# A change to a kernel

A Trainium2 kernel in Tile. Each change is traced through the code before it is run; then its result is given, and at the end why.

## The reference

~~~python
import numpy as np
import jax
import jax.numpy as jnp
def _softmax(x, axis=-1):
    return jax.nn.softmax(x, axis=axis)
def _gelu(x):
    return jax.nn.gelu(x, approximate=True)
def _silu(x):
    return jax.nn.silu(x)
def _sigmoid(x):
    return jax.nn.sigmoid(x)
def _layernorm(x, axis=-1, eps=1e-5):
    m = jnp.mean(x, axis=axis, keepdims=True)
    v = jnp.var(x, axis=axis, keepdims=True)
    return (x - m) / jnp.sqrt(v + eps)
def _scatter_add(tgt, idx, src, axis=0):
    return tgt.at[idx].add(src)
def _segment_sum(src, seg, n):
    return jax.ops.segment_sum(src, seg, n)
kernel_name = 'mk_adj_preln_d2_adj_128_7e5ce6'
def setup_inputs(seed: int = 0):
    np.random.seed(seed)
    _w = jnp.asarray
    def _rec_inputs():
        import jax
        import jax.numpy as jnp
        _gk = jax.random.key(seed)
        x = -0.000929 + 1 * jax.random.normal(jax.random.fold_in(_gk, 1), (3327, 128), jnp.float32)
        _w = (1.0 + jnp.arange(3327, dtype=jnp.float32)) ** -0.5
        _w = _w / _w.mean()
        _pij = jnp.clip(0.00120228 * _w[:, None] * _w[None, :], 0.0, 1.0)
        _a = jax.random.uniform(jax.random.fold_in(_gk, 2), (3327, 3327)) < _pij
        _a = jnp.logical_or(_a, jnp.eye(3327, dtype=bool))
        _af = _a.astype(jnp.float32)
        _af = _af * jax.random.uniform(jax.random.fold_in(_gk, 3), (3327, 3327), jnp.float32, 0.05, 1)
        adj = _af
        return x, adj
    x, adj = _rec_inputs()
    def _L0_gnn_setup():
        import jax, jax.numpy as jnp
        import numpy as np
        N = 8192
        F = 128
        key = jax.random.key(seed)
        k1, k2, k3 = jax.random.split(key, 3)
        x = jax.random.normal(k1, (N, F), dtype=jnp.float32)
        adj = jax.random.uniform(k2, (N, N), dtype=jnp.float32)
        limit = float(np.sqrt(6.0 / (F + F)))
        weight = jax.random.uniform(k3, (F, F), dtype=jnp.float32, minval=-limit, maxval=limit)
        return {'x': x, 'adj': adj, 'weight': weight}
    _L0_gnn_all = _L0_gnn_setup()
    _L0_gnn_in = {k: v for k, v in _L0_gnn_all.items() if k in ('weight', )}
    del _L0_gnn_all
    def _L1_gnn_setup():
        import jax, jax.numpy as jnp
        import numpy as np
        N = 1024
        D = 128
        H = 8
        key = jax.random.key(seed)
        ks = jax.random.split(key, 7)
        s = (D * H) ** (-0.5)
        return {'x': jax.random.normal(ks[0], (N, D), dtype=jnp.float32), 'spatial_encoding': jax.random.normal(ks[1], (N, N), dtype=jnp.float32), 'edge_encoding': jax.random.normal(ks[2], (N, N), dtype=jnp.float32), 'Wq': jax.random.normal(ks[3], (D * H, D), dtype=jnp.float32) * s, 'Wk': jax.random.normal(ks[4], (D * H, D), dtype=jnp.float32) * s, 'Wv': jax.random.normal(ks[5], (D * H, D), dtype=jnp.float32) * s, 'Wo': jax.random.normal(ks[6], (D, D * H), dtype=jnp.float32) * s}
    _L1_gnn_all = _L1_gnn_setup()
    _L1_gnn_in = {k: v for k, v in _L1_gnn_all.items() if k in ('Wq', 'Wk', 'Wv', 'Wo', )}
    del _L1_gnn_all
    return {
        "x": x,
        "adj": adj,
        "L0_gnn_weight": _L0_gnn_in["weight"],
        "L1_gnn_Wq": _L1_gnn_in["Wq"],
        "L1_gnn_Wk": _L1_gnn_in["Wk"],
        "L1_gnn_Wv": _L1_gnn_in["Wv"],
        "L1_gnn_Wo": _L1_gnn_in["Wo"],
    }
def reference(x, adj, L0_gnn_weight, L1_gnn_Wq, L1_gnn_Wk, L1_gnn_Wv, L1_gnn_Wo):
    import jax
    import jax.numpy as jnp
    def _L0_gnn_ref(x, adj, weight):
        import jax, jax.numpy as jnp
        import numpy as np
        N = 8192
        F = 128
        n = adj.shape[0]
        adj_hat = adj + jnp.eye(n, dtype=adj.dtype)
        deg = jnp.sum(adj_hat, axis=1)
        d_inv_sqrt = (deg + 1e-08) ** (-0.5)
        support = d_inv_sqrt[:, None] * adj_hat * d_inv_sqrt[None, :]
        out = jnp.matmul(jnp.matmul(support, x), weight)
        return jax.nn.relu(out)
    def _L1_gnn_ref(x, spatial_encoding, edge_encoding, Wq, Wk, Wv, Wo):
        import jax, jax.numpy as jnp
        import numpy as np
        N = 1024
        D = 128
        H = 8
        n, d = x.shape
        h = Wq.shape[0] // d
        scale = d ** (-0.5)
        q = (x @ Wq.T).reshape(d, n, h)
        k = (x @ Wk.T).reshape(d, n, h)
        v = (x @ Wv.T).reshape(d, n, h)
        a = jnp.einsum('dnh,dmh->dnm', q, k) * scale
        a = a + spatial_encoding + edge_encoding
        a = jax.nn.softmax(a, axis=2)
        out = jnp.einsum('dnm,dmh->dnh', a, v)
        out = out.reshape(n, h * d)
        return out @ Wo.T
    h = jnp.maximum(_layernorm(x, axis=-1), 0.0)
    x = x + _L0_gnn_ref(h, adj, L0_gnn_weight)
    h = jnp.maximum(_layernorm(x, axis=-1), 0.0)
    x = x + _L1_gnn_ref(h, adj, adj, L1_gnn_Wq, L1_gnn_Wk, L1_gnn_Wv, L1_gnn_Wo)
    return x
_drawn_inputs = setup_inputs
def setup_inputs(seed=0):
    import zlib
    import numpy as np
    out = dict(_drawn_inputs(seed))
    spreads = {}
    factors = {'L1_gnn_Wq': 8.0, 'L1_gnn_Wk': 8.0, 'L1_gnn_Wv': 6.345, 'L1_gnn_Wo': 8.0}
    for name, (base, spread) in spreads.items():
        noise = np.random.default_rng([zlib.crc32(name.encode()), seed]).standard_normal(out[name].shape)
        drawn = base * np.exp(spread * noise) if base else spread * noise
        out[name] = jnp.asarray(drawn.astype(out[name].dtype))
    for name, factor in factors.items():
        out[name] = (out[name] * factor).astype(out[name].dtype)
    return out
~~~

## The kernel

This version passes the check below.

~~~python
from contextlib import ExitStack
from functools import partial
import concourse.bass as bass
import concourse.tile as tile
from concourse import mybir
from concourse._compat import with_exitstack
from concourse.masks import make_identity
F32 = mybir.dt.float32
F32R = mybir.dt.float32r
U32 = mybir.dt.uint32
AF = mybir.ActivationFunctionType
ALU = mybir.AluOpType
AX = mybir.AxisListType
PSUM = bass.MemoryType.PSUM
DRAM = bass.MemoryType.DRAM
P = 128
N = 3327
D = 128
H = 8
E = D * H
NT = (N + P - 1) // P
MJ = NT
W = 512
MP = MJ * P
JH = MJ // 2
KQ = MP // 8
GH = 8
C = 16
U = 16
LATE = 6
SEGMENTS = [0, *(4 * k * k for k in range(2, 29)), N]
NS = len(SEGMENTS) - 1
SLOTS = [135, 27, *[20] * 4, *[15] * 6, *[13] * (NT - 12)]
FIRST_SLOT = [sum(SLOTS[:t]) for t in range(NT + 1)]
MODERATE = 20.0
NO_EDGE = -1.0e30
X = H + 2
R = 32
LOWEST = -3.0e38
LN_EPS = 1e-5
DEG_EPS = 1e-8
class Later:
    def __init__(self):
        self.now, self.steps, self.n = 0, [], 0
    def __call__(self, tiles, step):
        self.n += 1
        self.steps.append((self.now + tiles, self.n, step))
    def run(self, upto):
        while found := sorted(x for x in self.steps if x[0] <= upto):
            self.steps.remove(found[0])
            found[0][2]()
    def tile_done(self):
        self.run(self.now)
        self.now += 1
    def rest(self):
        self.run(float("inf"))
def rows_of(t: int) -> int:
    return min(P, N - t * P)
@with_exitstack
def kernel_body(
    ctx: ExitStack,
    tc: tile.TileContext,
    x: bass.AP,
    adj: bass.AP,
    adj_t: bass.AP,
    w0: bass.AP,
    wq_t: bass.AP,
    wk_t: bass.AP,
    wv_t: bass.AP,
    wo_t: bass.AP,
    out: bass.AP,
):
    nc = tc.nc
    const = ctx.enter_context(tc.tile_pool(name="const", bufs=1))
    dram = ctx.enter_context(tc.tile_pool(name="dram", bufs=1, space=DRAM))
    ident = const.tile([P, P], F32, name="ident")
    make_identity(nc, ident)
    eps = const.tile([P, 1], F32, name="eps")
    nc.gpsimd.memset(eps, LN_EPS)
    q_d = dram.tile([D, N * H], F32, name="q_d")
    k_d = dram.tile([D, N * H], F32, name="k_d")
    v_d = dram.tile([D + 4, N * H], F32, name="v_d")
    o_d = dram.tile([D, N, H], F32, name="o_d")
    x1_d = dram.tile([N, D], F32, name="x1_d")
    qt_d = dram.tile([(D + 3) * C, MP], F32, name="qt_d")
    kt_d = dram.tile([(D + 3) * C, MP], F32, name="kt_d")
    zeros_d = dram.tile([2, W], F32, name="zeros_d")
    kn_d = dram.tile([N, E], F32, name="kn_d")
    vn_d = dram.tile([N, E + P], F32, name="vn_d")
    edges_d = dram.tile([N, D + 3, X], F32, name="edges_d")
    few = const.tile([1, 1], mybir.dt.int32, name="few")
    edge_adj = const.tile([P, FIRST_SLOT[-1]], F32, name="edge_adj")
    edge_col = const.tile([P, FIRST_SLOT[-1]], mybir.dt.int32, name="edge_col")
    nc.vector.memset(edge_adj, 0.0)
    def layernorm_relu(pool, h, xt, r):
        stats = pool.tile([P, nc.vector.BN_STATS_DIM], F32, tag="ln_stats", name="ln_stats")
        nc.vector.bn_stats(stats[:r], xt)
        mv = pool.tile([P, nc.vector.BN_AGGR_DIM], F32, tag="ln_mv", name="ln_mv")
        nc.vector.bn_aggr(mv[:r], stats[:r])
        rstd = pool.tile([P, 1], F32, tag="ln_rstd", name="ln_rstd")
        nc.scalar.activation(rstd[:r], mv[:r, 1:2], AF.Sqrt, bias=eps[:r])
        nc.vector.reciprocal(rstd[:r], rstd[:r])
        shift = pool.tile([P, 1], F32, tag="ln_shift", name="ln_shift")
        nc.vector.tensor_scalar(
            shift[:r], mv[:r, 0:1], rstd[:r], -1.0, ALU.mult, ALU.mult
        )
        nc.scalar.activation(h, xt, AF.Relu, bias=shift[:r], scale=rstd[:r])
    def find_edges(pool, t, a, r, unfit, whole, places):
        rounds = 2 if t == 0 else 1
        n = rounds * NS * 8
        value = pool.tile([P, 2, NS, 8], F32, tag="value", name="value")
        at = pool.tile([P, 2, NS, 8], U32, tag="at", name="at")
        for i in range(rounds):
            for k in range(NS):
                segment = a[:r, SEGMENTS[k] : SEGMENTS[k + 1]]
                nc.vector.max(out=value[:r, i, k, :], in_=segment)
                nc.vector.max_index(
                    out=at[:r, i, k, :], in_max=value[:r, i, k, :], in_values=segment
                )
                if i < rounds - 1:
                    nc.vector.match_replace(
                        out=segment, in_to_replace=value[:r, i, k, :], in_values=segment,
                        imm_value=0.0,
                    )
        column = pool.tile([P, 2 * NS * 8], F32, tag="column", name="column")
        nc.vector.tensor_copy(
            column[:r, :n], at[:r, :rounds].rearrange("p i k x -> p (i k x)")
        )
        nc.vector.tensor_tensor(
            column[:r, :n], column[:r, :n],
            whole[:r, :rounds].rearrange("p i k x -> p (i k x)"), ALU.add,
        )
        missed = pool.tile([P, 2], F32, tag="missed", name="missed")
        nc.vector.memset(missed, 0.0)
        nc.vector.tensor_reduce(
            missed[:r, 0:1], value[:r, rounds - 1, :, 7], AX.X, ALU.max
        )
        slots, s0 = SLOTS[t], FIRST_SLOT[t]
        turns = slots // 8 + 1
        top = pool.tile([P, 8 * turns], F32, tag=f"top{turns}", name="top")
        top_at = pool.tile([P, 8 * turns], U32, tag=f"top_at{turns}", name="top_at")
        listed = value[:r, :rounds].rearrange("p i k x -> p (i k x)")
        for i in range(turns):
            eight = slice(8 * i, 8 * i + 8)
            nc.vector.max(out=top[:r, eight], in_=listed)
            nc.vector.max_index(out=top_at[:r, eight], in_max=top[:r, eight], in_values=listed)
            nc.vector.match_replace(
                out=listed, in_to_replace=top[:r, eight], in_values=listed, imm_value=0.0
            )
        nc.vector.tensor_copy(missed[:r, 1:2], top[:r, slots : slots + 1])
        nc.vector.tensor_reduce(unfit[:r, 2, t : t + 1], missed[:r], AX.X, ALU.max)
        nc.vector.tensor_copy(edge_adj[:r, s0 : s0 + slots], top[:r, :slots])
        place = pool.tile([P, 8 * turns], F32, tag=f"place{turns}", name="place")
        nc.vector.tensor_copy(place[:r], top_at[:r])
        of = pool.tile([P, 8 * turns], F32, tag=f"of{turns}", name="of")
        if r < P:
            nc.vector.memset(of, 0.0)
        hit = pool.tile([P, 2 * NS * 8], F32, tag="hit", name="hit")
        for i in range(slots):
            nc.vector.scalar_tensor_tensor(
                hit[:r, :n], places[:r, :n], place[:r, i : i + 1], column[:r, :n],
                op0=ALU.is_equal, op1=ALU.mult, accum_out=of[:r, i : i + 1],
            )
        none = pool.tile([P, 8 * turns], F32, tag=f"none{turns}", name="none")
        nc.vector.memset(none, 8192.0)
        nc.vector.tensor_scalar(
            none[:r], top[:r], 0.0, 8192.0, ALU.is_le, ALU.mult
        )
        nc.vector.tensor_tensor(
            edge_col[:, s0 : s0 + slots], of[:, :slots], none[:, :slots], ALU.add
        )
    with (
        tc.tile_pool(name="l0", bufs=1) as l0,
        tc.tile_pool(name="small", bufs=4) as small,
    ):
        dis = l0.tile([P, NT], F32, name="dis")
        unfit = l0.tile([P, 3, NT], F32, name="unfit")
        nc.vector.memset(unfit, 0.0)
        minus_moderate = l0.tile([P, 1], F32, name="minus_moderate")
        nc.vector.memset(minus_moderate, -MODERATE)
        whole = l0.tile([P, 2, NS, 8], F32, name="whole")
        for k in range(NS):
            nc.vector.memset(whole[:, :, k, :], float(SEGMENTS[k]))
        places_i = l0.tile([P, 2 * NS * 8], mybir.dt.int32, name="places_i")
        nc.gpsimd.iota(places_i, [[1, 2 * NS * 8]], base=0, channel_multiplier=0)
        places = l0.tile([P, 2 * NS * 8], F32, name="places")
        nc.vector.tensor_copy(places, places_i)
        hs = l0.tile([P, NT, D], F32, name="hs")
        x_sb = l0.tile([P, NT, D], F32, name="x_sb")
        w0_sb = l0.tile([D, D], F32, name="w0_sb")
        nc.scalar.dma_start(out=w0_sb, in_=w0)
        wqkv = l0.tile([D, 3, E], F32, name="wqkv")
        for i, w in enumerate((wq_t, wk_t, wv_t)):
            nc.scalar.dma_start(out=wqkv[:, i, :], in_=w)
        full = (NT - 1) * P
        nc.scalar.dma_start(
            out=x_sb[:, : NT - 1, :], in_=x[:full, :].rearrange("(t p) f -> p t f", p=P)
        )
        nc.scalar.dma_start(out=x_sb[: N - full, NT - 1, :], in_=x[full:, :])
        with (
            tc.tile_pool(name="adj_rows", bufs=4) as adj_rows,
            tc.tile_pool(name="junk", bufs=1) as junk,
            tc.tile_pool(name="found", bufs=2) as found,
        ):
            for t in range(NT):
                r = rows_of(t)
                a = adj_rows.tile([P, N], F32, tag="a", name="a")
                nc.sync.dma_start(out=a[:r], in_=adj[t * P : t * P + r, :])
                deg = small.tile([P, 1], F32, tag="deg", name="deg")
                by = junk.tile([P, N], F32, tag="by", name="by")
                nc.scalar.activation(by[:r], a[:r], AF.Copy, accum_out=deg[:r])
                nc.scalar.activation(
                    by[:r], a[:r], AF.Relu, bias=minus_moderate[:r],
                    accum_out=unfit[:r, 0, t : t + 1],
                )
                nc.scalar.activation(
                    by[:r], a[:r], AF.Relu, scale=-1.0, accum_out=unfit[:r, 1, t : t + 1]
                )
                find_edges(found, t, a, r, unfit, whole, places)
                nc.vector.tensor_scalar(
                    deg[:r], deg[:r], 1.0, DEG_EPS, ALU.add, ALU.add
                )
                nc.scalar.activation(deg[:r], deg[:r], AF.Sqrt)
                nc.vector.reciprocal(dis[:r, t : t + 1], deg[:r])
                h = small.tile([P, D], F32, tag="h", name="h")
                layernorm_relu(small, h[:r], x_sb[:r, t, :], r)
                nc.vector.tensor_scalar_mul(hs[:r, t, :], h[:r], dis[:r, t : t + 1])
        with (
            tc.tile_pool(name="adj_cols", bufs=2) as adj_cols,
            tc.tile_pool(name="work", bufs=2) as work,
            tc.tile_pool(name="ps_agg", bufs=2, space=PSUM) as ps_agg,
            tc.tile_pool(name="ps_z", bufs=2, space=PSUM) as ps_z,
            tc.tile_pool(name="ps_tr", bufs=2, space=PSUM) as ps_tr,
            tc.tile_pool(name="ps_qkv", bufs=2, space=PSUM) as ps_qkv,
        ):
            ps = ps_tr.tile([D, P], F32, tag="tr", name="tr_unfit")
            peak = small.tile([P, 1], F32, tag="deg", name="peak")
            nc.vector.tensor_reduce(peak, unfit, AX.XY, ALU.max)
            nc.tensor.transpose(ps[:1, :], peak, ident)
            nc.vector.tensor_reduce(peak[:1], ps[:1, :], AX.X, ALU.max)
            nc.vector.tensor_scalar(few, peak[:1], 0.0, None, ALU.is_le)
            for n0 in range(0, N, W):
                w = min(W, N - n0)
                at = adj_cols.tile([P, NT, W], F32, tag="at", name="at")
                for t0 in range(0, NT - 1, 5):
                    nc.sync.dma_start(
                        out=at[:, t0 : t0 + 5, :w],
                        in_=adj_t[t0 * P : (t0 + 5) * P, n0 : n0 + w].rearrange(
                            "(t p) n -> p t n", p=P
                        ),
                    )
                nc.sync.dma_start(
                    out=at[: N - full, NT - 1, :w], in_=adj_t[full:, n0 : n0 + w]
                )
                agg = ps_agg.tile([D, W], F32, tag="agg", name="agg")
                for t in range(NT):
                    r = rows_of(t)
                    nc.tensor.matmul(
                        agg[:, :w], hs[:r, t, :], at[:r, t, :w],
                        start=(t == 0), stop=(t == NT - 1),
                    )
                    if t == 0:
                        for c0 in range(0, w, P):
                            own = (n0 + c0) // P
                            ro = rows_of(own)
                            nc.tensor.matmul(
                                agg[:, c0 : c0 + ro], hs[:ro, own, :], ident[:ro, :ro],
                                start=False, stop=False,
                            )
                agg_sb = work.tile([D, W], F32, tag="agg_sb", name="agg_sb")
                nc.vector.tensor_copy(agg_sb[:, :w], agg[:, :w])
                for c0 in range(0, w, P):
                    t = (n0 + c0) // P
                    r = rows_of(t)
                    z = ps_z.tile([P, D], F32, tag="z", name="z")
                    nc.tensor.matmul(
                        z[:r], agg_sb[:, c0 : c0 + r], w0_sb, start=True, stop=True
                    )
                    y = work.tile([P, D], F32, tag="y", name="y")
                    nc.scalar.activation(y[:r], z[:r], AF.Relu, scale=dis[:r, t : t + 1])
                    x1 = work.tile([P, D], F32, tag="x1", name="x1")
                    nc.vector.tensor_add(x1[:r], y[:r], x_sb[:r, t, :])
                    nc.scalar.dma_start(out=x1_d[t * P : t * P + r, :], in_=x1[:r])
                    h = work.tile([P, D], F32, tag="h1", name="h1")
                    layernorm_relu(small, h[:r], x1[:r], r)
                    tr = ps_tr.tile([D, P], F32, tag="tr", name="tr")
                    nc.tensor.transpose(tr[:, :r], h[:r], ident[:r, :r])
                    ht = work.tile([D, P], F32, tag="ht", name="ht")
                    nc.scalar.copy(ht[:, :r], tr[:, :r])
                    qkv = work.tile([P, 3, E], F32, tag="qkv", name="qkv")
                    for i, dst in enumerate((q_d, k_d, v_d)):
                        for e0 in range(0, E, 512):
                            ps = ps_qkv.tile([P, 512], F32, tag="ps", name="ps")
                            nc.tensor.matmul(
                                ps[:r], ht[:, :r], wqkv[:, i, e0 : e0 + 512],
                                start=True, stop=True,
                            )
                            to = qkv[:r, i, e0 : e0 + 512]
                            if i == 0:
                                nc.scalar.mul(to, ps[:r], 0.5 * D**-0.5)
                            elif i == 1:
                                nc.vector.tensor_copy(to, ps[:r])
                            else:
                                nc.any.tensor_copy(to, ps[:r])
                        flat = dst[:D].rearrange("a b -> (a b)").rearrange("(r c) -> r c", c=E)
                        nc.sync.dma_start(
                            out=flat[t * P : t * P + r, :], in_=qkv[:r, i, :]
                        )
    def load_heads(eng, nat, src, d, n):
        by_row = src.rearrange("s (m h) -> s m h", h=H)[d : d + n, :, :]
        first = by_row[:, : (P - 1) * MJ, :].rearrange("s (p j) h -> p s j h", j=MJ)
        eng.dma_start(
            out=nat[:112].rearrange("p s j h -> p s (j h)"),
            in_=first[:112].rearrange("p s j h -> p s (j h)"),
        )
        rest = by_row[:, 112 * MJ :, :]
        eng.dma_start(
            out=nat[112 : P - 1].rearrange("p s j h -> p s (j h)"),
            in_=rest[:, : 15 * MJ, :].rearrange("s (p j) h -> p s (j h)", j=MJ),
        )
        eng.dma_start(
            out=nat[P - 1 :, :, : MJ - 1, :].rearrange("p s j h -> p s (j h)"),
            in_=rest[:, 15 * MJ :, :].rearrange("s (p j) h -> p s (j h)", p=1),
        )
    with (
        tc.tile_pool(name="prep", bufs=2) as prep,
        tc.tile_pool(name="ps_prep", bufs=6, space=PSUM) as ps_prep,
    ):
        none = prep.tile([P, MP], F32, tag="none", name="none")
        nc.vector.memset(none, 0.0)
        for dst in (qt_d, kt_d):
            nc.scalar.dma_start(out=dst[D * C :, :], in_=none[: 3 * C, :])
        nc.scalar.dma_start(out=zeros_d, in_=none[:2, :W])
        nc.scalar.dma_start(
            out=v_d[D:].rearrange("d (a x) -> (d a) x", a=24),
            in_=none[:96, : N * H // 24],
        )
        for g in range(D // GH):
            for which, src, dst in (("q", q_d, qt_d), ("k", k_d, kt_d)):
                nat = prep.tile([P, GH, MJ, H], F32, tag="nat", name="nat")
                nc.gpsimd.memset(nat[96:P, :, MJ - 1, :], 0.0)
                load_heads(nc.sync, nat, src, g * GH, GH)
                pad = prep.tile([P, MJ, GH, C], F32R, tag="pad", name="pad")
                pad_s = pad.rearrange("p j s h -> p s j h")
                nc.gpsimd.tensor_copy(pad_s[:, :, :, :H], nat)
                nc.vector.tensor_tensor(
                    pad_s[:, :, :, H:], nat, pad_s.bitcast(F32)[:, :, :, :H], ALU.subtract
                )
                heads_t = prep.tile([P, MP], F32R, tag="heads_t", name="heads_t")
                by_tile = heads_t.rearrange("k (p j) -> k j p", j=MJ)
                for j0 in range(0, MJ, 4):
                    nj = min(4, MJ - j0)
                    ps = ps_prep.tile([P, 4, P], F32, tag="ps", name="ps")
                    for j in range(nj):
                        nc.tensor.transpose(
                            ps[:, j, :],
                            pad.bitcast(F32)[:, j0 + j, :, :].rearrange("p s x -> p (s x)"),
                            ident,
                        )
                    if (j0 // 4) % 2:
                        nc.scalar.copy(by_tile[:, j0 : j0 + nj, :], ps[:, :nj, :])
                    else:
                        nc.vector.tensor_copy(by_tile[:, j0 : j0 + nj, :], ps[:, :nj, :])
                if which == "k":
                    last = heads_t[:, N - 1 : N].bitcast(F32)
                    nc.vector.tensor_copy(heads_t[:, N:], last)
                nc.scalar.dma_start(
                    out=dst[g * P : (g + 1) * P, :], in_=heads_t.bitcast(F32)
                )
    def over_edges():
        with (
            tc.tile_pool(name="ps_turn", bufs=2, space=PSUM) as ps_turn,
            tc.tile_pool(name="ps_sum", bufs=1, space=PSUM) as ps_sum,
            ExitStack() as pools,
        ):
            def turned(by_head, src, n0, w, out):
                xs = by_head.tile([P, w * H], F32, tag=f"xs{w}", name="xs")
                nc.sync.dma_start(out=xs, in_=src[:D, n0 * H : (n0 + w) * H])
                xs = xs.rearrange("d (n h) -> d h n", h=H)
                for i in range((w + P - 1) // P):
                    r = min(P, w - i * P)
                    ps = ps_turn.tile([P, H, P], F32, tag="ps", name="ps_turn")
                    for h in range(H):
                        nc.tensor.transpose(ps[:r, h, :], xs[:, h, i * P : i * P + r], ident)
                    to = out(i).rearrange("p (h d) -> p h d", h=H)
                    nc.scalar.copy(to[:r, : H // 2], ps[:r, : H // 2])
                    nc.vector.tensor_copy(to[:r, H // 2 :], ps[:r, H // 2 :])
            with (
                tc.tile_pool(name="by_head", bufs=2) as by_head,
                tc.tile_pool(name="by_node", bufs=6) as by_node,
            ):
                for src, dst, more in ((k_d, kn_d, 0), (v_d, vn_d, P)):
                    for n0 in range(0, N, W):
                        w = min(W, N - n0)
                        rows = []
                        def row(i):
                            rows.append(
                                by_node.tile([P, E + more], F32, tag=f"row{more}", name="row")
                            )
                            if more:
                                nc.gpsimd.memset(rows[-1][:, E:], 1.0)
                            return rows[-1][:, :E]
                        turned(by_head, src, n0, w, row)
                        for i, x in enumerate(rows):
                            r = min(P, w - i * P)
                            nc.scalar.dma_start(
                                out=dst[n0 + i * P : n0 + i * P + r, :], in_=x[:r]
                            )
            gathered = pools.enter_context(tc.tile_pool(name="gathered", bufs=1))
            first = pools.enter_context(tc.tile_pool(name="first", bufs=1))
            edge = pools.enter_context(tc.tile_pool(name="edge", bufs=2))
            kgs = [gathered.tile([P, E], F32, name=f"kg{b}") for b in range(4)]
            vgs = [gathered.tile([P, E + P], F32, name=f"vg{b}") for b in range(4)]
            for tile_ in kgs + vgs:
                nc.gpsimd.memset(tile_, 0.0)
            turn = 0
            for t in range(NT):
                r, slots, s0 = rows_of(t), SLOTS[t], FIRST_SLOT[t]
                a = edge_adj[:, s0 : s0 + slots]
                factor = edge.tile([P, SLOTS[0]], F32, tag="factor", name="factor")
                bias = edge.tile([P, SLOTS[0]], F32, tag="bias", name="bias")
                nc.scalar.activation(factor[:, :slots], a, AF.Exp, scale=-2.0)
                nc.vector.tensor_scalar(
                    factor[:, :slots], factor[:, :slots], -1.0, 1.0, ALU.mult, ALU.add
                )
                nc.vector.tensor_scalar(
                    bias[:, :slots], a, 0.0, NO_EDGE, ALU.is_le, ALU.mult
                )
                nc.vector.tensor_tensor(bias[:, :slots], bias[:, :slots], a, ALU.add)
                qn = edge.tile([P, E], F32, tag="qn", name="qn")
                if r < P:
                    nc.gpsimd.memset(qn, 0.0)
                turned(edge, q_d, t * P, r, lambda i: qn)
                pool = first if t == 0 else edge
                scores = pool.tile(
                    [P, SLOTS[0] if t == 0 else SLOTS[1], D], F32,
                    tag=f"scores{t == 0}", name="scores",
                )
                def gather(buffers, table, s):
                    to = buffers[turn % len(buffers)]
                    nc.gpsimd.indirect_dma_start(
                        to, None, table[:, :],
                        bass.IndirectOffsetOnAxis(
                            edge_col[:, s0 + s : s0 + s + 1].bitcast(U32), 0
                        ),
                        bounds_check=N - 1, oob_is_err=False,
                    )
                    return to
                for s in range(slots):
                    kg = gather(kgs, kn_d, s)
                    turn += 1
                    product = edge.tile([P, E], F32, tag="product", name="product")
                    nc.vector.tensor_tensor(product, kg, qn, ALU.mult)
                    nc.vector.tensor_reduce(
                        scores[:, s, :], product.rearrange("p (h d) -> p d h", h=H),
                        AX.X, ALU.add,
                    )
                    nc.scalar.activation(
                        scores[:, s, :], scores[:, s, :], AF.Identity, bias=bias[:, s : s + 1]
                    )
                found = edge.tile([P, D + 3, X], F32, tag="found", name="found")
                nc.gpsimd.memset(found[:, D:], 0.0)
                most = edge.tile([P, D], F32, tag="most", name="most")
                all_scores = scores[:, :slots]
                nc.vector.tensor_reduce(
                    most, all_scores.rearrange("p s d -> p d s"), AX.X, ALU.max
                )
                nc.scalar.copy(found[:, :D, 0], most)
                nc.vector.tensor_tensor(
                    all_scores, all_scores,
                    most.rearrange("p (o d) -> p o d", o=1).to_broadcast([P, slots, D]),
                    ALU.subtract,
                )
                nc.scalar.activation(all_scores, all_scores, AF.Exp, scale=2.0)
                sums = ps_sum.tile([P, 3, 512], F32, tag="sums", name="sums")
                for s in range(slots):
                    vg = gather(vgs, vn_d, s)
                    turn += 1
                    part = edge.tile([P, E + P], F32, tag="part", name="part")
                    nc.vector.scalar_tensor_tensor(
                        part.rearrange("p (x d) -> p x d", d=D),
                        vg.rearrange("p (x d) -> p x d", d=D),
                        factor[:, s : s + 1],
                        scores[:, s : s + 1, :].to_broadcast([P, H + 1, D]),
                        op0=ALU.mult, op1=ALU.mult,
                    )
                    for b in range(3):
                        nc.tensor.matmul(
                            sums[:, b, : 3 * P], ident, part[:, b * 3 * P : (b + 1) * 3 * P],
                            start=(s == 0), stop=(s == slots - 1),
                        )
                for b in range(3):
                    nc.scalar.copy(
                        found[:, :D, 1 + 3 * b : 4 + 3 * b].rearrange("p d x -> p x d"),
                        sums[:, b, : 3 * P].rearrange("p (x d) -> p x d", d=D),
                    )
                nc.scalar.dma_start(
                    out=edges_d[t * P : t * P + r].rearrange("p d x -> p (d x)"),
                    in_=found[:r].rearrange("p d x -> p (d x)"),
                )
    def attention(turn, sparse):
        with (
            tc.tile_pool(name="fixed", bufs=1) as fixed,
            tc.tile_pool(name="weights", bufs=14) as weights,
            tc.tile_pool(name="small", bufs=2) as small,
            tc.tile_pool(name="ps_s", bufs=2, space=PSUM) as ps_s,
            tc.tile_pool(name="ps_t", bufs=3, space=PSUM) as ps_t,
            tc.tile_pool(name="ps_o", bufs=1, space=PSUM) as ps_o,
        ):
            if not sparse:
                adj_r = [fixed.tile([P, MP], F32, name=f"adj_r{i}") for i in range(4)]
                adj_k = fixed.tile([P, 2, JH, W], F32, name="adj_k")
                sink = fixed.tile([P, 2, KQ], F32, name="sink")
                for i in range(4):
                    nc.gpsimd.memset(adj_r[i][:, N:], LOWEST)
            qs = [fixed.tile([P, W], F32R, name=f"q{b}") for b in range(4)]
            ks = [fixed.tile([P, MP // 2], F32R, name=f"k{b}") for b in range(4)]
            nats = [fixed.tile([P, 2, JH, H], F32, name=f"nat{b}") for b in range(4)]
            vs = [fixed.tile([P, 2, JH, R], F32, name=f"v{b}") for b in range(2)]
            hopes = [fixed.tile([P, 4, X], F32, name=f"hope{b}") for b in range(8)]
            tops = [fixed.tile([P, 4, 5], F32, name=f"top{b}") for b in range(4)]
            negs = [fixed.tile([P, 4], F32, name=f"neg{b}") for b in range(4)]
            halves = fixed.tile([P, 4, 2], F32R, name="halves")
            nc.vector.memset(halves.bitcast(F32), 0.0)
            for b in range(4):
                nc.vector.memset(qs[b].bitcast(F32), 0.0)
                nc.vector.memset(ks[b].bitcast(F32), 0.0)
                for c in range(2):
                    lo = 64 * c + 2 * C
                    nc.vector.memset(ks[b].bitcast(F32)[lo : lo + 2, :], 1.0)
            for b in range(2):
                nc.gpsimd.memset(vs[b], 0.0)
                nc.gpsimd.memset(vs[b][:, :, :, H : H + 1], 1.0)
            for b in range(4):
                nc.vector.memset(tops[b], LOWEST)
                nc.vector.memset(negs[b], 0.0)
            for b in range(8):
                nc.vector.memset(hopes[b], 0.0)
            def load(d, b, n0, w):
                q = qt_d[bass.ds(d * C, C), n0 : n0 + w]
                k = kt_d[bass.ds(d * C, C), :]
                v = v_d[bass.ds(d, 2), :].rearrange("s x -> (s x)")
                to_q, to_k = qs[b % 4].bitcast(F32), ks[b % 4].bitcast(F32)
                if sparse:
                    for i in range(0, (w + P - 1) // P, 1 if w % P else w // P):
                        r = min(P, w - i * P)
                        n = 1 if w % P else w // P
                        nc.sync.dma_start(
                            out=hopes[b][:r, i : i + n, :],
                            in_=edges_d[
                                n0 + i * P : n0 + (i + n - 1) * P + r, bass.ds(d, 1), :
                            ].rearrange("(i p) o x -> p (i o) x", i=n),
                        )
                for c in range(2):
                    lo, keys = 64 * c, slice(c * MP // 2, (c + 1) * MP // 2)
                    for at, rows in (
                        (0, q), (C, q[H:]), (C + H, q[:H]), (2 * C, zeros_d[:, :w]),
                    ):
                        at += lo
                        nc.sync.dma_start(out=to_q[at : at + rows.shape[0], :w], in_=rows)
                    for at in (lo, lo + C):
                        nc.sync.dma_start(out=to_k[at : at + C, :], in_=k[:, keys])
                    nc.sync.dma_start(
                        out=nats[b % 4][:, c].rearrange("p j h -> p (j h)"),
                        in_=v[c * MP // 2 * H : (c + 1) * MP // 2 * H].rearrange(
                            "(p x) -> p x", p=P
                        ),
                    )
            later = Later()
            def maxima(b, w):
                subs = [(i, min(P, w - i * P)) for i in range((w + P - 1) // P)]
                top, neg, q_to, k_by = tops[b % 4], negs[b % 4], qs[b % 4], ks[b % 4]
                def quarter(i, r, g, behind=1):
                    ps = ps_s.tile([P, 2, 512], F32, tag="ps", name="ps")
                    keys = slice(g * KQ, (g + 1) * KQ)
                    for c in (1 - behind, behind):
                        rows = slice(64 * c, 64 * c + 64)
                        nc.tensor.matmul(
                            ps[:r, c, :KQ],
                            q_to[rows, i * P : i * P + r],
                            k_by[rows, keys],
                            start=True, stop=True,
                        )
                    if sparse:
                        if i == 0 and g == 0:
                            nc.gpsimd.tensor_copy(top[:, :, 4], hopes[b][:, :, 0])
                        nc.vector.tensor_reduce(
                            top[:r, i, g : g + 1], ps[:r, :, :KQ], AX.XY, ALU.max
                        )
                    else:
                        nc.vector.tensor_tensor_reduce(
                            out=sink[:r],
                            in0=ps[:r, :, :KQ],
                            in1=adj_r[i][:r].rearrange("p (c k) -> p c k", c=2)[:, :, keys],
                            op0=ALU.add,
                            op1=ALU.max,
                            scale=1.0,
                            scalar=LOWEST,
                            accum_out=top[:r, i, g : g + 1],
                        )
                    if g == 3:
                        nc.vector.tensor_reduce(
                            neg[:r, i : i + 1], top[:r, i], AX.X, ALU.max, negate=True
                        )
                def halve():
                    upper, lower = halves[:, :, 0], halves[:, :, 1]
                    nc.gpsimd.tensor_copy(upper, neg)
                    nc.gpsimd.tensor_tensor(lower, neg, upper.bitcast(F32), ALU.subtract)
                def place():
                    ps = ps_s.tile([P, 2, 512], F32, tag="ps", name="pt_max")
                    for i, r in subs:
                        nc.tensor.transpose(
                            ps[:2, 0, i * P : i * P + r],
                            halves.bitcast(F32)[:r, i, :],
                            ident[:r, :r],
                        )
                    def below_q():
                        for c in range(2):
                            lo = 64 * c + 2 * C
                            nc.scalar.copy(q_to[lo : lo + 2, :w], ps[:2, 0, :w])
                    later(1, below_q)
                return [
                    *[partial(quarter, i, r, g) for i, r in subs for g in range(4)],
                    halve,
                    place,
                ]
            def attend(d, b, n0, w, others):
                subs = [(i, min(P, w - i * P)) for i in range((w + P - 1) // P)]
                even = w + w % 2
                vb = vs[b % 2]
                nc.gpsimd.tensor_copy(vb[:, :, :, :H], nats[b % 4])
                es, po = {}, []
                def weight(t):
                    c, j = t % 2, t // 2
                    m = P if t < MJ - 1 else P - 1
                    rows = slice(64 * c, 64 * c + 64)
                    ps = ps_t.tile([P, W], F32, tag="pt", name="pt")
                    nc.tensor.matmul(
                        ps[:m, :even],
                        ks[b % 4][rows].rearrange("k (p j) -> k j p", j=JH)[:, j, :m],
                        qs[b % 4][rows, :even],
                        start=True, stop=True,
                    )
                    e = weights.tile([P, W], F32, tag="e", name="e")
                    if sparse:
                        nc.scalar.activation(e[:m, :w], ps[:m, :w], AF.Exp, scale=2.0)
                    else:
                        a = adj_k[:m, c, j, :w]
                        nc.vector.tensor_tensor(e[:m, :w], ps[:m, :w], a, ALU.add)
                        later(
                            2,
                            lambda: nc.scalar.activation(
                                e[:m, :w], e[:m, :w], AF.Exp, scale=2.0
                            ),
                        )
                    es[t] = e
                def products(ts):
                    if not po:
                        po.append(ps_o.tile([P, W], F32, tag="po", name="po"))
                    for t in ts:
                        m = P if t < MJ - 1 else P - 1
                        g = t % 4
                        nc.tensor.matmul(
                            po[0][g * R : (g + 1) * R, :w], vb[:m, t % 2, t // 2, :],
                            es.pop(t)[:m, :w],
                            start=(t < 4), stop=(t + 4 >= MJ),
                        )
                def evacuate():
                    ot = small.tile([P, W], F32, tag="ot", name="ot")
                    nc.scalar.copy(ot[:, :w], po[0][:, :w])
                    if sparse:
                        edges_weigh()
                    later(2, lambda: fold_up(ot))
                def fold_up(ot):
                    ps = ps_s.tile([P, 2, 512], F32, tag="ps", name="pt_out")
                    pt = ps[:, 0].rearrange("p (i g x) -> p i x g", i=4, g=4)
                    for i, r in subs:
                        nc.tensor.transpose(
                            ps[:r, 0, i * P : (i + 1) * P], ot[:, i * P : i * P + r], ident
                        )
                    later(1, lambda: divide(pt))
                def edges_weigh():
                    hope = hopes[b]
                    by = small.tile([P, 4], F32, tag="by", name="by")
                    nc.gpsimd.tensor_tensor(by, hope[:, :, 0], negs[b % 4], ALU.add)
                    nc.scalar.activation(by, by, AF.Exp, scale=2.0)
                    nc.gpsimd.tensor_tensor(
                        hope[:, :, 1:], hope[:, :, 1:],
                        by.rearrange("p (i o) -> p i o", o=1).to_broadcast([P, 4, X - 1]),
                        ALU.mult,
                    )
                def divide(pt):
                    both = small.tile([P, 4, H + 1], F32, tag="both", name="both")
                    inv = small.tile([P, 4, 1], F32, tag="inv", name="inv")
                    o = small.tile([P, 4, H], F32, tag="o", name="o")
                    for i, r in subs if w % P else [(slice(0, len(subs)), P)]:
                        i = i if isinstance(i, slice) else slice(i, i + 1)
                        n = i.stop - i.start
                        nc.vector.tensor_reduce(both[:r, i], pt[:r, i, : H + 1], AX.X, ALU.add)
                        if sparse:
                            nc.gpsimd.tensor_tensor(
                                both[:r, i], both[:r, i], hopes[b][:r, i, 1:], ALU.add
                            )
                        nc.vector.reciprocal(inv[:r, i], both[:r, i, H : H + 1])
                        nc.vector.tensor_tensor(
                            o[:r, i], both[:r, i, :H], inv[:r, i].to_broadcast([r, n, H]), ALU.mult
                        )
                        lo = n0 + i.start * P
                        nc.sync.dma_start(
                            out=o_d[bass.ds(d, 1), lo : lo + (n - 1) * P + r, :].rearrange(
                                "o (i p) h -> p (o i) h", i=n
                            ),
                            in_=o[:r, i],
                        )
                for t in range(MJ):
                    weight(t)
                    for step, of_scores in others.get(t, ()):
                        step(behind=t % 2) if of_scores else step()
                    if t % 4 == 3 or t == MJ - 1:
                        later(LATE, lambda ts=range(t - t % 4, t + 1): products(ts))
                    later.tile_done()
                later(LATE, evacuate)
            for n0 in range(0, N, W):
                w = min(W, N - n0)
                for d in range(3):
                    load(d, d, n0, w)
                if not sparse:
                    for i in range((w + P - 1) // P):
                        r = min(P, w - i * P)
                        nc.scalar.dma_start(
                            out=adj_r[i][:r, :N], in_=adj[n0 + i * P : n0 + i * P + r, :]
                        )
                    for c in range(2):
                        at = adj_t[c * MP // 2 : min(N, (c + 1) * MP // 2), n0 : n0 + w]
                        whole = P if c == 0 else 112
                        nc.scalar.dma_start(
                            out=adj_k[:whole, c, :, :w],
                            in_=at[: whole * JH].rearrange("(p j) n -> p j n", j=JH),
                        )
                        if c:
                            nc.scalar.dma_start(
                                out=adj_k[whole : P - 1, c, :, :w],
                                in_=at[whole * JH : (P - 1) * JH].rearrange(
                                    "(p j) n -> p j n", j=JH
                                ),
                            )
                            nc.scalar.dma_start(
                                out=adj_k[P - 1 : P, c, : JH - 1, :w],
                                in_=at[(P - 1) * JH :].rearrange("(p j) n -> p j n", p=1),
                            )
                nb = 8 if sparse else 4
                steps = [maxima(b, w) for b in range(nb)]
                ahead = (len(steps[0]) - 2) * 3 // 8
                with tc.manual_schedule():
                    for step in steps[0] + steps[1][:ahead]:
                        step()
                    later.rest()
                with tc.For_i(0, D, turn) as d, tc.manual_schedule():
                    for u in range(turn):
                        load(d + u + 3, (u + 3) % nb, n0, w)
                        rest, more = steps[(u + 1) % nb][ahead:], steps[(u + 2) % nb][:ahead]
                        place, halve, others = rest.pop(), rest.pop(), {}
                        for i, step in enumerate(rest + more):
                            t = MJ * i // len(rest + more)
                            others.setdefault(t, []).append((step, True))
                            if i == len(rest) - 1:
                                others.setdefault(t + 2, []).append((halve, False))
                                others.setdefault(t + 5, []).append((place, False))
                        attend(d + u, u % nb, n0, w, others)
                    later.rest()
    flag = nc.values_load(
        few[0:1, 0:1],
        min_val=0, max_val=1,
        skip_runtime_bounds_check_because="a comparison gives it as 0 or 1",
    )
    with tc.If(flag > 0) as is_sparse:
        over_edges()
        attention(U, True)
    with is_sparse.Else():
        attention(4, False)
    with (
        tc.tile_pool(name="last", bufs=3) as last_pool,
        tc.tile_pool(name="wo", bufs=1) as wo_pool,
        tc.tile_pool(name="ps_lt", bufs=2, space=PSUM) as ps_lt,
        tc.tile_pool(name="ps_l", bufs=2, space=PSUM) as ps_l,
    ):
        wo_sb = wo_pool.tile([P, H, D], F32, name="wo_sb")
        nc.scalar.dma_start(out=wo_sb, in_=wo_t.rearrange("(c p) f -> p c f", p=P))
        o_rows = o_d.rearrange("a n h -> (a n h)").rearrange("(r c) -> r c", c=E)
        for t in range(NT):
            r = rows_of(t)
            o = last_pool.tile([P, E], F32, tag="o_rows", name="o_rows")
            nc.sync.dma_start(out=o[:r], in_=o_rows[t * P : t * P + r, :])
            pt = ps_lt.tile([P, H, P], F32, tag="pt", name="pt_last")
            for c in range(H):
                nc.tensor.transpose(
                    pt[:, c, :r], o[:r, c * P : (c + 1) * P], ident[:r, :r]
                )
            ot = last_pool.tile([P, H, P], F32, tag="ot_last", name="ot_last")
            nc.vector.tensor_copy(ot[:, : H // 2, :r], pt[:, : H // 2, :r])
            nc.scalar.copy(ot[:, H // 2 :, :r], pt[:, H // 2 :, :r])
            po = ps_l.tile([P, D], F32, tag="po_last", name="po_last")
            for c in range(H):
                nc.tensor.matmul(
                    po[:r], ot[:, c, :r], wo_sb[:, c, :], start=(c == 0), stop=(c == H - 1)
                )
            y = last_pool.tile([P, D], F32, tag="y_last", name="y_last")
            x1 = last_pool.tile([P, D], F32, tag="x1_last", name="x1_last")
            nc.scalar.dma_start(out=x1[:r], in_=x1_d[t * P : t * P + r, :])
            nc.vector.tensor_add(y[:r], po[:r], x1[:r])
            nc.sync.dma_start(out=out[t * P : t * P + r, :], in_=y[:r])
def kernel(x, adj, L0_gnn_weight, L1_gnn_Wq, L1_gnn_Wk, L1_gnn_Wv, L1_gnn_Wo):
    import numpy as np
    import concourse.bacc as bacc
    from concourse.bass_utils import run_bass_kernel_spmd
    def given(a):
        return np.ascontiguousarray(a)
    ins = {
        "x": given(x),
        "adj": given(adj),
        "adj_t": given(np.asarray(adj).T),
        "w0": given(L0_gnn_weight),
        "wq_t": given(np.asarray(L1_gnn_Wq).T),
        "wk_t": given(np.asarray(L1_gnn_Wk).T),
        "wv_t": given(np.asarray(L1_gnn_Wv).T),
        "wo_t": given(np.asarray(L1_gnn_Wo).T),
    }
    nc = bacc.Bacc("TRN2", target_bir_lowering=False, num_devices=1)
    arrays, args = {}, {}
    for name, a in ins.items():
        arrays[f"in_{name}_dram"] = a
        args[name] = nc.dram_tensor(
            f"in_{name}_dram", a.shape, mybir.dt.from_np(a.dtype), kind="ExternalInput"
        ).ap()
    args["out"] = nc.dram_tensor("out_dram", (N, D), F32, kind="ExternalOutput").ap()
    with tile.TileContext(nc) as tc:
        kernel_body(tc, **args)
    r = run_bass_kernel_spmd(nc, [arrays], core_ids=[0])
    return r.results[0]["out_dram"]
~~~

## The check

Each version is built for the chip and then run in the instruction-level simulator with its race detector on. The run must end, and the outputs must be finite and agree with the reference within bounds. A version can fail by a data race, a semaphore race, a deadlock, NaN or inf, wrong values, a read of memory that it has not written, or a refusal by the build. The simulator fills memory that was never written with NaN and refuses most reads of bytes that still belong to an earlier tile. Tile gives a tile its slot at its first write; tiles of one tag take their slots in the order in which the code first writes them, while other ready work may be reordered; a deadlock over slots is found when the kernel is built.

## Change 1, to the kernel above

~~~diff
--- before.py
+++ after.py
@@ -21,6 +21,7 @@
 NT = (N + P - 1) // P
 MJ = NT
 W = 512
+CHUNKS = [*((i * W, W) for i in range(5)), (5 * W, 384), (5 * W + 384, 383)]
 MP = MJ * P
 JH = MJ // 2
 KQ = MP // 8
@@ -720,8 +721,7 @@
                         later(LATE, lambda ts=range(t - t % 4, t + 1): products(ts))
                     later.tile_done()
                 later(LATE, evacuate)
-            for n0 in range(0, N, W):
-                w = min(W, N - n0)
+            for n0, w in CHUNKS:
                 for d in range(3):
                     load(d, d, n0, w)
                 if not sparse:
~~~

### Trace

1. Hunks, in order.
   - Hunk 1 adds `CHUNKS`: five pairs `(i*512, 512)`, then `(2560, 384)` and `(2944, 383)`.
   - Hunk 2 makes `attention` loop over those pairs in place of `range(0, N, W)`. It affects query widths in `qs`, `hopes`, `tops`, `negs`, `adj_r`, `adj_k`, the PSUM tags `ps`, `pt`, `po`, and writes to `o_d`. The first stage and `over_edges` keep their own loops.

2. Coverage. 5·512 = 2560, 2560+384 = 2944, 2944+383 = 3327 = N. There are no gaps or overlaps, and still seven chunks. The old tail was 3072 with 255. NT = 26, MP = 3328, JH = 13, KQ = 416. No width exceeds W = 512, so every tile and bank still holds its slice.

3. Loads. For w = 384, `range(0, 3, 3)` gives i = 0, n = 3, r = 128, so rows n0 to n0+383 of `edges_d` go into `hopes[b][:128, 0:3, :]`. For w = 383 the trips are i = 0, 1, 2 with n = 1 and r = 128, 128, 127; the last starts at 3200 and ends at 3326. Both sides match. The q and zero loads use `:w`. These are legal.

4. Does the odd width read unwritten q? `even = w + w % 2` is 384 for 383, so `qs[...][rows, :even]` reads column 383. The preceding 384-wide chunk wrote it, and the memset wrote it before that. `e[:m, :w]` and `products` stop at w, so the extra column is not used. Closed.

5. Sub-tiles. `subs` has three entries in both new chunks, so `steps[0]` has 12 quarters plus `halve` and `place`. `ahead = 12 * 3 // 8 = 4`: all four quarters of i = 0. `rest` has 8 quarters after the two pops and `more` has 4.
   - Quarter i goes to t = 26·i//12: 0, 2, 4, 6, 8, 10, 13, 15, 17, 19, 21, 23.
   - At i = 7, t = 15, so `halve` is at 17 and `place` at 20. All required `neg` columns are written before `halve`, and `below_q` runs at the end of t = 21, within the 26 tiles and before the next attend.

6. Can the two `ps` slots lock up? `pt_max` is written at t = 20 and its `below_q` runs after t = 21; only the quarter at 21 comes between. `evacuate` runs after t = 6, `fold_up` after 8, `divide` after 9; no quarter lies at 9. Two slots suffice in each interval. For comparison, a 512 chunk puts `place` and a quarter at 19 and the next quarter at 21, also fitting. No cycle appears.

7. Does an unused fourth sub-tile poison anything? `halve` reads all of `neg`, and `edges_weigh` reads all four columns of `hope` and `negs[b % 4]`. Column 3 is initialised and then written by the 512 chunks, so it is never unwritten memory. It is not reloaded in the last two chunks, however, and `hope[:, :, 1:]` is multiplied again at each use: 16 uses per buffer per chunk, 32 in all.
   - After d = 128, `negs[0]` column 3 is 0, while `hopes[4]` column 3 holds d = 124. Its factor exp(2·hope0) can exceed 1, and 32 products may overflow to inf in that dead column.
   - Readers: `both[:r, i]` adds `hopes[b][:r, i, 1:]` only for i in 0:3, or for the three entries of `subs`. `top[:, :, 4]` copies only `hope` column 0, which is not multiplied. `place` transposes only `subs`. The overflow therefore cannot reach an output; the stated check asks finite outputs.

8. `divide`. For 384, `[(slice(0, 3), P)]` gives n = 3, an output length 2·128+128 = 384, and `inv` broadcast to [128, 3, 8]; shapes agree. For 383 the three single pieces end at 3327. Partition 127 of the last piece is excluded by r = 127.
   - `fold_up` writes `ps[:r, 0, i*P:(i+1)*P]` for i < 3, exactly what `divide` reads.

9. Dense branch, also built. `adj_r` rows for i = 0 to 2 cover 2944 to 3326; `tensor_tensor_reduce` uses `:r` and the same KQ. `adj_k[..., :w]` is loaded and read with one w. Its second half has 112·13 + 15·13 + 12 = 1663 rows, matching 3327−1664. The `weight` addition uses `m`, 127 at t = 25, so the missing row is excluded.
   - With `turn = 4` and `nb = 4`, the same step lists apply.

10. PSUM use is unchanged: 2·2 + 3 + 1 = 8 banks. By the Trainium skill's PSUM page one matmul output must fit one bank; 416 and 384 fp32 columns do. `po` groups stay on separate 32-partition quadrants, so their starts do not clear one another.

11. Weighing. The riskiest access is the repeated scaling of stale `hope` column 3. `nc.vector.tensor_reduce(both[:r, i], ...)` and its `hopes[b][:r, i, 1:]` addition confine use to live sub-tiles. What remains is the chance that an unused overflow is itself rejected. The forecast is a pass.

Verdict before the run: it passes the check (chance of passing: 84 in 100).

### Result

The version produced NaN or inf.

~~~text
NonfiniteError: hope4_16011 has 7 nonfinite elements, 0.15190972222222224%
~~~

## Trying a fix

Step 7 found it: `hope4` is the tile it follows, and 7 elements at 0.1519% make 4608 = 128·4·9, the operand `hope[:, :, 1:]` that `edges_weigh` reads and scales in place. The check rejects the inf in the dead entries, which `edges_weigh` reads again at each use. Only reloaded rows may be scaled; partition 127 of sub-tile 2 at w = 383 is stale too.

~~~diff
--- before.py
+++ after.py
@@ -684,11 +684,17 @@
                     hope = hopes[b]
                     by = small.tile([P, 4], F32, tag="by", name="by")
-                    nc.gpsimd.tensor_tensor(by, hope[:, :, 0], negs[b % 4], ALU.add)
-                    nc.scalar.activation(by, by, AF.Exp, scale=2.0)
-                    nc.gpsimd.tensor_tensor(
-                        hope[:, :, 1:], hope[:, :, 1:],
-                        by.rearrange("p (i o) -> p i o", o=1).to_broadcast([P, 4, X - 1]),
-                        ALU.mult,
-                    )
+                    factors = by.rearrange("p (i o) -> p i o", o=1)
+                    for i, r in subs if w % P else [(slice(0, len(subs)), P)]:
+                        i = i if isinstance(i, slice) else slice(i, i + 1)
+                        n = i.stop - i.start
+                        nc.gpsimd.tensor_tensor(
+                            by[:r, i], hope[:r, i, 0], negs[b % 4][:r, i], ALU.add
+                        )
+                        nc.scalar.activation(by[:r, i], by[:r, i], AF.Exp, scale=2.0)
+                        nc.gpsimd.tensor_tensor(
+                            hope[:r, i, 1:], hope[:r, i, 1:],
+                            factors[:r, i].to_broadcast([r, n, X - 1]),
+                            ALU.mult,
+                        )
                 def divide(pt):
                     both = small.tile([P, 4, H + 1], F32, tag="both", name="both")
~~~

Each scaled row is now reloaded by `load` before its use, and its maximum includes `hope` column 0, so the exponent is at most about 0 and no factor compounds. `divide` reads exactly the same pieces. The new risks are the sliced broadcast, whose form matches that of `inv`, and three short chains per use at width 383, which add no tiles and no waiting cycle. Another hidden fault seems unlikely. Chance of passing: 90 in 100.

The patched version passed the check.

The run confirms that scaling only the live rows removes the nonfinite values; the patched version was not run on a chip. The patch cures the overflow and keeps `CHUNKS` whole. It gives up one chain over the whole tile for three per use at width 383. Nothing tested alone whether partition 127 of sub-tile 2 would have overflowed. The kernel before the change has the same scaling of unloaded entries in its 255-wide tail and should be mended too.

## Why change 1 failed

The deciding rule is the check's own: "NaN or inf" is listed as a failure with no limit to the outputs, so an inf in a dead part of an SBUF tile can be enough where an instruction still reads that part, as `edges_weigh` does here at each use.

Before the change the same lines ran over stale entries only in the last chunk, of width 255, for 16 uses per buffer. No line there bounds the factor; magnitude likely kept those entries finite. On a chip only dead entries would hold inf, since `divide` reads live rows.

The trace in hindsight. Step 7 reached the mechanism, then dismissed it: "The overflow therefore cannot reach an output; the stated check asks finite outputs." The first half holds; the second narrowed the check. Step 11 kept the "unused overflow" as a residual doubt.

The growth was left at "may overflow". The code shows no bound: the maximum that keeps `by` at most about 1 includes hope0 of the same d through `top[:, :, 4]`, and in column 3 of `hopes[4]` that pairing is broken. From a value near 1, an argument of `AF.Exp` near 2.8 per use (`scale` included) passes the fp32 range in 32 uses. In which chunk and at which entries it happened is not shown.

Step 7 also did not compare with the old tail, where one chunk ran this scaling; the new list makes it two in a row for column 3. It left out partition 127 of sub-tile 2 as well, which is live at width 384 and stale at 383.

To carry over. When a change adds chunks that leave part of a reused buffer unloaded, follow every in-place update over the full buffer, count its repetitions and ask what bounds the factor. Where the check rejects inf on the way, a dead column does not excuse an overflow.
